# A change to a kernel

A Trainium2 kernel in Tile for eight cores. Each change is traced through the code before it is run; then its result is given, and at the end why.

## The reference

~~~python
import numpy as np
import jax
import jax.numpy as jnp
def _softmax(x, axis=-1):
    return jax.nn.softmax(x, axis=axis)
def _gelu(x):
    return jax.nn.gelu(x, approximate=True)
def _silu(x):
    return jax.nn.silu(x)
def _sigmoid(x):
    return jax.nn.sigmoid(x)
def _layernorm(x, axis=-1, eps=1e-05):
    m = jnp.mean(x, axis=axis, keepdims=True)
    v = jnp.var(x, axis=axis, keepdims=True)
    return (x - m) / jnp.sqrt(v + eps)
def _scatter_add(tgt, idx, src, axis=0):
    return tgt.at[idx].add(src)
def _segment_sum(src, seg, n):
    return jax.ops.segment_sum(src, seg, n)
kernel_name = 'mk_seq_postln_d1_jaxref_r4_e854fa'
def setup_float32(seed: int=0):
    np.random.seed(seed)
    _w = jnp.asarray
    def _L0_attn_setup():
        import jax, jax.numpy as jnp
        import numpy as np
        B, S, D = (2, 512, 256)
        H = 16
        HD = D // H
        def _rope_tables(seq_len, head_dim, dtype):
            pos = jnp.arange(seq_len, dtype=dtype)
            inv = jnp.power(10000.0, -2.0 * jnp.arange(head_dim // 2, dtype=dtype) / head_dim)
            ang = pos[:, None] * inv[None, :]
            cos_pos = jnp.repeat(jnp.cos(ang), 2, axis=-1)
            sin_pos = jnp.repeat(jnp.sin(ang), 2, axis=-1)
            return (cos_pos, sin_pos)
        def _rotate_half_interleaved(x):
            x2 = jnp.stack([-x[..., 1::2], x[..., 0::2]], axis=-1)
            return x2.reshape(x.shape)
        key = jax.random.key(0)
        ks = jax.random.split(key, 4)
        scale = 1.0 / np.sqrt(D)
        return {'hidden_states': jax.random.normal(ks[0], (B, S, D), jnp.float32), 'Wq': jax.random.normal(ks[1], (D, D), jnp.float32) * scale, 'bq': jnp.zeros((D,), jnp.float32), 'Wk': jax.random.normal(ks[2], (D, D), jnp.float32) * scale, 'bk': jnp.zeros((D,), jnp.float32), 'Wv': jax.random.normal(ks[3], (D, D), jnp.float32) * scale, 'bv': jnp.zeros((D,), jnp.float32)}
    _L0_attn_in = _L0_attn_setup()
    def _L0_ffn_setup():
        import jax, jax.numpy as jnp
        import numpy as np
        DIM = 256
        def _reference_tuple_inner(x, W_r, W_k, W_v, mu_r, mu_k):
            B, T, C = x.shape
            x_prev = jnp.concatenate([jnp.zeros((B, 1, C), x.dtype), x[:, :-1, :]], axis=1)
            xr = mu_r * x + (1.0 - mu_r) * x_prev
            xk = mu_k * x + (1.0 - mu_k) * x_prev
            r = jax.nn.sigmoid(jnp.einsum('btc,dc->btd', xr, W_r))
            k = jnp.einsum('btc,dc->btd', xk, W_k)
            k_act = jnp.square(jax.nn.relu(k))
            out = r * jnp.einsum('btc,dc->btd', k_act, W_v)
            new_state = x[:, -1, :]
            return (out, new_state)
        key = jax.random.key(0)
        ks = jax.random.split(key, 6)
        B, T, C = (8, 512, DIM)
        x = jax.random.normal(ks[0], (B, T, C), dtype=jnp.float32)
        s = 1.0 / np.sqrt(C)
        W_r = jax.random.uniform(ks[1], (C, C), jnp.float32, -s, s)
        W_k = jax.random.uniform(ks[2], (C, C), jnp.float32, -s, s)
        W_v = jax.random.uniform(ks[3], (C, C), jnp.float32, -s, s)
        mu_r = jax.random.uniform(ks[4], (C,), jnp.float32)
        mu_k = jax.random.uniform(ks[5], (C,), jnp.float32)
        return {'x': x, 'W_r': W_r, 'W_k': W_k, 'W_v': W_v, 'mu_r': mu_r, 'mu_k': mu_k}
    _L0_ffn_in = _L0_ffn_setup()
    _d = {'L0_attn_hidden_states': _L0_attn_in['hidden_states'], 'L0_attn_Wq': _L0_attn_in['Wq'], 'L0_attn_bq': _L0_attn_in['bq'], 'L0_attn_Wk': _L0_attn_in['Wk'], 'L0_attn_bk': _L0_attn_in['bk'], 'L0_attn_Wv': _L0_attn_in['Wv'], 'L0_attn_bv': _L0_attn_in['bv'], 'L0_ffn_W_r': _L0_ffn_in['W_r'], 'L0_ffn_W_k': _L0_ffn_in['W_k'], 'L0_ffn_W_v': _L0_ffn_in['W_v'], 'L0_ffn_mu_r': _L0_ffn_in['mu_r'], 'L0_ffn_mu_k': _L0_ffn_in['mu_k']}
    _x0 = _d['L0_attn_hidden_states']
    _d['L0_attn_hidden_states'] = jax.random.normal(jax.random.fold_in(jax.random.key(0), 1), (2, 2048, 256), dtype=_x0.dtype)
    del _x0
    return _d
def reference_float32(L0_attn_hidden_states, L0_attn_Wq, L0_attn_bq, L0_attn_Wk, L0_attn_bk, L0_attn_Wv, L0_attn_bv, L0_ffn_W_r, L0_ffn_W_k, L0_ffn_W_v, L0_ffn_mu_r, L0_ffn_mu_k):
    def _L0_attn_ref(hidden_states, Wq, bq, Wk, bk, Wv, bv):
        import jax, jax.numpy as jnp
        import numpy as np
        B, S, D = (2, 512, 256)
        H = 16
        HD = D // H
        def _rope_tables(seq_len, head_dim, dtype):
            pos = jnp.arange(seq_len, dtype=dtype)
            inv = jnp.power(10000.0, -2.0 * jnp.arange(head_dim // 2, dtype=dtype) / head_dim)
            ang = pos[:, None] * inv[None, :]
            cos_pos = jnp.repeat(jnp.cos(ang), 2, axis=-1)
            sin_pos = jnp.repeat(jnp.sin(ang), 2, axis=-1)
            return (cos_pos, sin_pos)
        def _rotate_half_interleaved(x):
            x2 = jnp.stack([-x[..., 1::2], x[..., 0::2]], axis=-1)
            return x2.reshape(x.shape)
        b, s, d = hidden_states.shape
        q = hidden_states @ Wq + bq
        k = hidden_states @ Wk + bk
        v = hidden_states @ Wv + bv
        q = q.reshape(b, s, H, HD).transpose(0, 2, 1, 3)
        k = k.reshape(b, s, H, HD).transpose(0, 2, 1, 3)
        v = v.reshape(b, s, H, HD).transpose(0, 2, 1, 3)
        cos_pos, sin_pos = _rope_tables(s, HD, hidden_states.dtype)
        q = q * cos_pos + _rotate_half_interleaved(q) * sin_pos
        k = k * cos_pos + _rotate_half_interleaved(k) * sin_pos
        scores = jnp.einsum('bhqd,bhkd->bhqk', q, k) / jnp.sqrt(jnp.asarray(HD, hidden_states.dtype))
        probs = jax.nn.softmax(scores, axis=-1)
        ctx = jnp.einsum('bhqk,bhkd->bhqd', probs, v)
        ctx = ctx.transpose(0, 2, 1, 3).reshape(b, s, d)
        return ctx
    def _L0_ffn_ref(x, W_r, W_k, W_v, mu_r, mu_k):
        import jax, jax.numpy as jnp
        import numpy as np
        DIM = 256
        def _reference_tuple_inner(x, W_r, W_k, W_v, mu_r, mu_k):
            B, T, C = x.shape
            x_prev = jnp.concatenate([jnp.zeros((B, 1, C), x.dtype), x[:, :-1, :]], axis=1)
            xr = mu_r * x + (1.0 - mu_r) * x_prev
            xk = mu_k * x + (1.0 - mu_k) * x_prev
            r = jax.nn.sigmoid(jnp.einsum('btc,dc->btd', xr, W_r))
            k = jnp.einsum('btc,dc->btd', xk, W_k)
            k_act = jnp.square(jax.nn.relu(k))
            out = r * jnp.einsum('btc,dc->btd', k_act, W_v)
            new_state = x[:, -1, :]
            return (out, new_state)
        return _reference_tuple_inner(x, W_r, W_k, W_v, mu_r, mu_k)[0]
    x = L0_attn_hidden_states
    x = _layernorm(x + _L0_attn_ref(x, L0_attn_Wq, L0_attn_bq, L0_attn_Wk, L0_attn_bk, L0_attn_Wv, L0_attn_bv), axis=-1)
    x = _layernorm(x + _L0_ffn_ref(x, L0_ffn_W_r, L0_ffn_W_k, L0_ffn_W_v, L0_ffn_mu_r, L0_ffn_mu_k), axis=-1)
    return x
_drawn_inputs = setup_float32
def setup_float32(seed=0):
    import zlib
    import numpy as np
    out = dict(_drawn_inputs(seed))
    spreads = {'L0_attn_bq': (0.0, 0.8), 'L0_attn_bk': (0.0, 0.8), 'L0_attn_bv': (0.0, 0.1)}
    factors = {'L0_ffn_W_r': 3.17, 'L0_ffn_mu_r': 6.415}
    for name, (base, spread) in spreads.items():
        noise = np.random.default_rng([zlib.crc32(name.encode()), seed]).standard_normal(out[name].shape)
        drawn = base * np.exp(spread * noise) if base else spread * noise
        out[name] = jnp.asarray(drawn.astype(out[name].dtype))
    for name, factor in factors.items():
        out[name] = (out[name] * factor).astype(out[name].dtype)
    return out
def setup_inputs():
    return {k: jnp.asarray(v).astype(jnp.bfloat16) for k, v in setup_float32(0).items()}
def reference(**inputs):
    out = reference_float32(**{k: v.astype(jnp.float32) for k, v in inputs.items()})
    return jax.tree.map(lambda v: v.astype(jnp.bfloat16), out)
~~~

## The kernel

This version passes the check below. Parts that the changes do not touch are left out, as marked.

~~~python
import contextlib
import numpy as np
import ml_dtypes
import concourse.bass as bass
import concourse.tile as tile
from concourse import mybir
BF = mybir.dt.bfloat16
F32 = mybir.dt.float32
ACT = mybir.ActivationFunctionType
ALU = mybir.AluOpType
GROUPS = [list(range(8))]
S = 2048
D = 256
NA = 386
# ... lines 15 to 23 left out
def _tables():
# ... lines 25 to 31 left out
    ident = np.eye(128, dtype=np.float32)
# ... lines 33 to 38 left out
    return tab, tabe, mask, np.concatenate([ident, dup, perm], axis=1)
def kernel(tc, ins, outs):
# ... lines 41 to 43 left out
    bf = ml_dtypes.bfloat16
    tab_np, tabe_np, mask_np, const_np = _tables()
    tab_d = nc.inline_tensor(tab_np.astype(bf), name="ropetab")
    tabe_d = nc.inline_tensor(tabe_np.astype(bf), name="ropeext")
    mask_d = nc.inline_tensor(mask_np, name="maskx")
    const_d = nc.inline_tensor(const_np.astype(bf), name="constm")
    PE, AC, DV = mybir.EngineType.PE, mybir.EngineType.Activation, mybir.EngineType.DVE
    with contextlib.ExitStack() as st:
# ... lines 52 to 61 stand in the diff
        wq = cp.tile([128, 2, D], BF, name="wq")
        wkk = cp.tile([128, 2, D], BF, name="wkk")
        wv = cp.tile([128, 2, D], BF, name="wv")
        const = cp.tile([128, 384], BF, name="const")
        brow = [cp.tile([64, 4], BF, name=f"brow{i}") for i in range(2)]
        tabe = cp.tile([128, 2], BF, name="tabe")
        maskx = cp.tile([2, 1], F32, name="maskx")
        xe = cp.tile([2, D], BF, name="xe")
        bvb = cp.tile([128, D], BF, name="bvb")
        mu = cp.tile([128, 2, 2], BF, name="mu")
        wf = {n: cp.tile([128, 2, D], BF, name=n) for n in ("W_r", "W_k", "W_v")}
# ... lines 73 to 91 left out
        nc.sync.dma_start(out=xe[0:1, :], in_=x[0][bass.ds(offs[0] + 127, 1), :])
        nc.sync.dma_start(out=xe[1:2, :], in_=x[0][bass.ds(offs[3] + 511, 1), :])
# ... lines 94 to 99 left out
        ident = const[:, 0:128]
# ... lines 101 to 103 left out
        dummy = cp.tile([128, 512], BF, name="dummy")
        vaug = cp.tile([128, 16, 16, 32], BF, name="vaug")
# ... lines 106 to 108 left out
        xeT = cp.tile([128, 2, 2], BF, name="xeT")
# ... lines 110 to 112 left out
        xbv = cp.tile([128, 4, D], F32, name="xbv")
        xbve = cp.tile([2, D], F32, name="xbve")
        mv1 = cp.tile([128, 4, 2], F32, name="mv1")
        rs1 = cp.tile([128, 4], F32, name="rs1")
        mv2 = cp.tile([128, 3, 2], F32, name="mv2")
        rs2 = cp.tile([128, 3], F32, name="rs2")
        def stack(src, dst, eng):
            eng.tensor_copy(out=dst[..., 0:16], in_=src)
            nd = len(src.shape)
            pat = "p a (i two) -> p a i two" if nd == 3 else "p b a (i two) -> p b a i two"
            s2 = src.rearrange(pat, two=2)
            d2 = dst[..., 16:32].rearrange(pat, two=2)
            eng.tensor_copy(out=d2[..., 0], in_=s2[..., 1])
            eng.tensor_copy(out=d2[..., 1], in_=s2[..., 0])
        def stack_w(n, w, eng, g0, g1):
            for h in range(2) if g1 - g0 > 1 else (slice(0, 2),):
                s = w[:, h, 64 * g0 : 64 * g1]
                d = wst[n][:, h, g0:g1, :]
                if isinstance(h, slice):
                    stack(
                        s.rearrange("p h (a e) -> p h a e", e=16),
                        d.rearrange("p h g (a e) -> p h (g a) e", e=32),
                        eng,
                    )
                else:
                    stack(
                        s.rearrange("p (a e) -> p a e", e=16), d.rearrange("p g (a e) -> p (g a) e", e=32), eng
                    )
        nc.gpsimd.memset(vaug[:, 0:4, :, 16:32], 1.0)
        nc.gpsimd.memset(vaug[:, 4:16, :, 16:32], 1.0)
        nc.gpsimd.memset(mv1[:], 1.0)
        stack_w("q", wq, nc.gpsimd, 1, 4)
        stack_w("k", wkk, nc.gpsimd, 1, 4)
        nc.gpsimd.dma_start(out=bvb[:], in_=ins["L0_attn_bv"][None, :].to_broadcast([128, D]))
        for i, n in enumerate(("mu_r", "mu_k")):
            nc.gpsimd.dma_start(out=mu[:, i, :], in_=ins["L0_ffn_" + n].rearrange("(h p) -> p h", p=128))
        for n in ("W_r", "W_k", "W_v"):
            nc.gpsimd.dma_start(out=wf[n][:], in_=ins["L0_ffn_" + n].rearrange("(h p) d -> p h d", p=128))
        for t in (1, 2, 3, 0):
# ... lines 152 to 171 stand in the diff
                for t in range(4):
                    nc.tensor.transpose(
                        ps[:, h, 128 * t : 128 * t + 128], xs[s][:, t, h * 128 : (h + 1) * 128], ident
                    )
            nc.vector.tensor_copy(out=xT[s][:], in_=ps[:])
        def proj_k(g, s, lo, hi):
            ps = mi([128, hi - lo], F32, "kps")
            for h in range(2):
                nc.tensor.matmul(
                    ps[:], lhsT=wst["k"][:, h, g, :], rhs=xT[s][:, h, lo:hi], start=h == 0, stop=h == 1
                )
            nc.vector.scalar_tensor_tensor(
                out=KT[g][s][:, lo:hi],
                in0=ps[:],
                scalar=bcol[:, 4 + g : 5 + g],
                in1=tab[s][:, lo:hi],
                op0=ALU.add,
                op1=ALU.mult,
            )
        qtmp = {}
        def q_first(g, parts, key):
            n = sum(p[1] for p in parts)
            ps = mi([128, n], F32, "qps")
            t = wk.tile([128, n], BF, tag=f"qt{key}", name="qtmp")
            qtmp[g, key] = t
            lo = 0
            for rhs, m, tb in parts:
                for h in range(2):
                    nc.tensor.matmul(
                        ps[:, lo : lo + m], lhsT=wst["q"][:, h, g, :], rhs=rhs(h), start=h == 0, stop=h == 1
                    )
                lo += m
            lo = 0
            for rhs, m, tb in parts:
                nc.vector.scalar_tensor_tensor(
                    out=t[:, lo : lo + m],
                    in0=ps[:, lo : lo + m],
                    scalar=bcol[:, g : g + 1],
                    in1=tb,
                    op0=ALU.add,
                    op1=ALU.mult,
                )
                lo += m
        def q_second(g, key, dst, eng=None):
            t = qtmp[g, key]
            ps = mi([128, t.shape[1]], F32, "qps2")
            nc.tensor.matmul(ps[:], lhsT=dup, rhs=t[:], start=True, stop=True)
            if eng is nc.scalar:
                nc.scalar.copy(out=dst, in_=ps[:])
            else:
                nc.vector.tensor_copy(out=dst, in_=ps[:])
        def qa1(g):
            q_first(
                g,
                [(lambda h: xT[0][:, h, 128:512], 384, tab[0][:, 128:512]), (lambda h: xeT[:, h, :], 2, tabe[:])],
                "A",
            )
        def qa2(g, eng=None):
            q_second(g, "A", QTA[g][:], eng)
        def qb1(gs):
            ps = mi([128, len(gs), 128], F32, "qbps")
            t = wk.tile([128, len(gs), 128], BF, tag=f"qtB{len(gs)}", name="qtmpB", bufs=1)
            qtmp["B", gs] = t
            for i, g in enumerate(gs):
# ... lines 236 to 239 left out
            for i, g in enumerate(gs):
                nc.vector.scalar_tensor_tensor(
# ... lines 242 to 245 left out
                    op0=ALU.add,
                    op1=ALU.mult,
                )
        def qb2(gs, eng=None):
            ps = mi([128, len(gs) * 128], F32, "qbps2")
            nc.tensor.matmul(
                ps[:], lhsT=dup, rhs=qtmp["B", gs][:].rearrange("p g n -> p (g n)"), start=True, stop=True
            )
            o = QTB[:, gs[0] : gs[-1] + 1, :].rearrange("p g n -> p (g n)")
            if eng is nc.scalar:
# ... lines 256 to 258 left out
        vdone = set()
        def proj_v(t2):
            ps = mi([128, 2, 256], F32, "vps")
# ... lines 262 to 271 left out
            nc.vector.tensor_copy(
                out=vaug[:, 2 * t2 : 2 * t2 + 2, :, 0:16], in_=ps[:].rearrange("p i (a e) -> p i a e", e=16)
            )
            vdone.update((2 * t2, 2 * t2 + 1))
        wT = {}
        def ffn_weights(n, i):
            ps = mi([128, 2, 256], BF, "wps")
            for ch in range(2):
                for dh in range(2):
                    nc.tensor.transpose(
                        ps[:, ch, dh * 128 : dh * 128 + 128], wf[n][:, dh, ch * 128 : ch * 128 + 128], ident
# ... lines 283 to 285 left out
            if i is None:
                wT[n] = t
                return
            cur = cp.tile([128, 2, 256], BF, name=n + "cur")
# ... lines 290 to 293 left out
            nc.gpsimd.tensor_scalar(out=muc[:], in0=mu[:, i, :], scalar1=-1.0, scalar2=1.0, op0=ALU.mult, op1=ALU.add)
            for ch in range(2):
                for o, m in ((cur, muf), (prv, muc)):
                    nc.gpsimd.tensor_scalar(
                        out=o[:, ch, :], in0=t[:, ch, :], scalar1=m[:, ch : ch + 1], scalar2=None, op0=ALU.mult
                    )
            wT[n] = (cur, prv)
        ctxT = {}
        hh = {}
        x1s = {}
        x1T = {"A": cp.tile([128, 2, 385], BF, name="x1TA"), "B": cp.tile([128, 2, 129], BF, name="x1TB")}
        def ln_var(dst, var):
# ... lines 306 to 323 stand in the diff
        def pa_bn(idx, r):
            h2 = hh[idx][:r].rearrange("p a e -> p (a e)")
            bn = wk.tile([128, 6], F32, tag="bn", name="bn")
            nc.vector.bn_stats(out=bn[:r, :], in_=h2)
            nc.vector.bn_aggr(out=mv1[:r, idx, :], in_=bn[:r, :])
        def norm1(idx, r, eng):
            x1 = wk.tile([128, D], BF, tag=f"x1{idx}", name=f"x1{idx}", bufs=1)
            x1s[idx] = x1
            eng.tensor_scalar(
                out=x1[:r, :],
                in0=hh[idx][:r].rearrange("p a e -> p (a e)"),
                scalar1=mv1[:r, idx, 0:1],
                scalar2=rs1[:r, idx : idx + 1],
                op0=ALU.subtract,
                op1=ALU.mult,
            )
        def norm_ext():
# ... lines 341 to 410 stand in the diff
        eB = cp.tile([128, 8, D], BF, name="eB")
        def gather(src, dst):
            with tc.collective(replica_groups=GROUPS, shared_outs=[dst], sems=1) as cc:
                (recv,) = cc.sems
                inc = cc.remote_dma_broadcast_einops(dst, src, remote_sem=recv, repeat="R p f -> S p R f")
                cc.wait_inc(recv, inc, acquire=[dst])
        ov = out.rearrange("b (c t p) d -> p (b c) t d", c=4, t=4, p=128)
        W = {"A": NA, "B": 128}
        groups = [[[("B", 0, k, h) for k in ks] for h in range(3)] for ks in ((0,), (1, 2, 3))]
        banks = [[("B", 0, k, 3) for k in range(4)]]
        banks += [[("A", g, k, h)] for g in range(4) for k in range(16) for h in range(4)]
        a_end = 2 + (len(banks) - 1) // 3
        groups += [banks[i : i + 3] for i in range(0, len(banks), 3)]
        banks = [
            [("B", g, k, h) for k in range(k0, k0 + 4)]
            for g in range(4)
# ... lines 427 to 443 stand in the diff
                    if u >= len(units):
                        continue
                    blk, g, k, h = units[u]
                    n = W[blk]
                    p = slice(32 * h, 32 * h + 32)
                    s, t = divmod(k, 4)
                    nc.tensor.matmul(
                        sc[:, b, u * n : u * n + n],
                        lhsT=KT[g][s][p, t * 128 : t * 128 + 128],
                        rhs=QTA[g][p, :] if blk == "A" else QTB[p, g, :],
# ... lines 454 to 456 left out
        def expo(i):
            if i < 3:
                pt = cp.tile([128, 3, 512], BF, name=f"ptx{i}")
            else:
                pt = pp.tile([128, 3, 512], BF, tag="pt", name="pt")
            pts[i] = pt
            b = 0
            while b < len(groups[i]):
                w = len(groups[i][b]) * W[groups[i][b][0][0]]
                e = b
                while e < len(groups[i]) and len(groups[i][e]) * W[groups[i][e][0][0]] == w:
                    e += 1
                nc.scalar.activation(out=pt[:, b:e, 0:w], in_=scs[i][:, b:e, 0:w], func=ACT.Exp, scale=0.25)
                b = e
        pend = []
        def av_add(i):
            for u in range(4):
# ... lines 474 to 508 stand in the diff
            m = g1 - g0
            ps = mi([128, m, 128], BF, "cpsB")
            for g in range(g0, g1):
                nc.tensor.transpose(ps[:, g - g0, :], ctxT["B", g][:], ident)
            v = ps[:].rearrange("p g (a e) -> p (g a) e", e=32)
            rd = wk.tile([128, 4 * m], F32, tag=f"rdB{i}", name="rd", bufs=1)
            nc.vector.reciprocal(out=rd[:], in_=v[:, :, 16])
            o = hb[:, 4 * g0 : 4 * g1, :]
            nc.vector.tensor_tensor(
                out=o, in0=v[:, :, 0:16], in1=rd[:].unsqueeze(2).to_broadcast([128, 4 * m, 16]), op=ALU.mult
            )
            o2 = o.rearrange("p a e -> p (a e)")
            nc.vector.tensor_tensor(out=o2, in0=o2, in1=xbv[:, 0, 64 * g0 : 64 * g1], op=ALU.add)
            nc.vector.bn_stats(out=bnb[:, i, :], in_=o2)
        feed, pre = {}, {}
        def at(slot, *fns):
            feed.setdefault(slot, []).extend(fns)
        def act(slot, *fns):
            pre.setdefault(slot, []).extend(fns)
# ... lines 528 to 536 left out
        for i, f in enumerate(early):
            at(2 + i, f)
        AV0 = 2 + len(early)
        at(AV0 - 1, end_early)
        later = []
        for g in range(1, 4):
            later += [lambda g=g: qa1(g), lambda g=g: qa2(g)] + [K(g, s) for s in range(4)]
        later += [lambda: qb1((1, 2, 3)), lambda: qb2((1, 2, 3))]
        for n, i in (("W_r", 0), ("W_k", 1), ("W_v", None)):
            later.append(lambda n=n, i=i: ffn_weights(n, i))
        for i, f in enumerate(later):
# ... lines 548 to 591 stand in the diff
            stack_w("q", wq, nc.vector, 0, 1)
# ... lines 593 to 605 stand in the diff
                        p0[:, 1 + i, 0:128], lhsT=wst[n][:, h, 0, :], rhs=xT[0][:, h, 0:128], start=h == 0, stop=h == 1
                    )
                nc.tensor.matmul(bps[:, 4 * i : 4 * i + 4], lhsT=perm, rhs=brow[i][:], start=True, stop=True)
                nc.vector.tensor_copy(out=bcol[:, 4 * i : 4 * i + 4], in_=bps[:, 4 * i : 4 * i + 4])
            qb0 = cp.tile([128, 128], BF, name="qb0")
            for o, b, c in ((qb0[:], 1, 0), (KT[0][0][:, 0:128], 2, 4)):
                nc.vector.scalar_tensor_tensor(
                    out=o,
                    in0=p0[:, b, 0:128],
                    scalar=bcol[:, c : c + 1],
                    in1=tab[0][:, 0:128],
                    op0=ALU.add,
                    op1=ALU.mult,
                )
            for h in range(2):
                for t in range(1, 4):
# ... lines 622 to 642 stand in the diff
                    f()
# ... lines 644 to 656 stand in the diff
            nc.vector.bn_aggr(out=mvb[:], in_=bnb[:].rearrange("p a b -> p (a b)"))
            ln_var(rsb[:], mvb[:, 1:2])
            ln_rs(rsb[:])
# ... lines 660 to 681 stand in the diff
~~~

## The check

Each version is built for the chip and then run in the instruction-level simulator with its race detector on. The run must end, and the outputs must be finite and agree with the reference within bounds. A version can fail by a data race, a semaphore race, a deadlock, NaN or inf, wrong values, a read of memory that it has not written, or a refusal by the build. The simulator fills memory that was never written with NaN and refuses most reads of bytes that still belong to an earlier tile. Tile gives a tile its slot at its first write; tiles of one tag take their slots in the order in which the code first writes them, while other ready work may be reordered; a deadlock over slots is found when the kernel is built.

## Change 1, to the kernel above

~~~diff
--- before.py
+++ after.py
@@ -52,10 +52,9 @@
         cp = st.enter_context(tc.sbuf_pool(name="cp", bufs=1))
         pp = st.enter_context(tc.sbuf_pool(name="pp", bufs=18))
         wk = st.enter_context(tc.sbuf_pool(name="wk", bufs=2))
+        ps_sc = st.enter_context(tc.psum_pool(name="ps_sc", bufs=2))
         ps_av = st.enter_context(tc.psum_pool(name="ps_av", bufs=1))
         ps_mi = st.enter_context(tc.psum_pool(name="ps_mi", bufs=1))
-        first_sc = st.enter_context(contextlib.ExitStack())
-        ps_sc = first_sc.enter_context(tc.psum_pool(name="ps_sc", bufs=2))
         pid = nc.sync.partition_id()
         xs = [cp.tile([128, 4, D], BF, name=f"xs{s}") for s in range(4)]
         tab = [cp.tile([128, 512], BF, name=f"tab{s}") for s in range(4)]
@@ -152,20 +151,15 @@
             nc.gpsimd.tensor_add(out=xbv[:, t, :], in0=xs[0][:, t, :], in1=bvb[:])
         nc.gpsimd.tensor_add(out=xbve[:], in0=xe[:], in1=bvb[0:2, :])
         spare = [None]
-        extra = []
         def mi(shape, dt, name):
-            if extra:
-                extra.append(extra.pop(0))
-                if extra[-1] is not None:
-                    return extra[-1].tile(shape, dt, tag="m2", name=name)
             if spare[0]:
                 spare[0] *= -1
                 if spare[0] > 0:
                     return ps_av.tile(shape, dt, tag="av", name=name)
             return ps_mi.tile(shape, dt, tag="mi", name=name)
-        def warm(ps, n, w=512):
+        def warm(ps, n, w=512, start=True):
             for _ in range(n):
-                nc.tensor.matmul(ps[:, 0:w], lhsT=dummy[:, 0:128], rhs=dummy[:, 0:w], start=True, stop=True)
+                nc.tensor.matmul(ps[:, 0:w], lhsT=dummy[:, 0:128], rhs=dummy[:, 0:w], start=start, stop=True)
         def transpose_slab(s):
             ps = mi([128, 2, 512], BF, "tps")
             for h in range(2):
@@ -306,18 +300,22 @@
             nc.scalar.activation(out=dst, in_=var, func=ACT.Ln, bias=eps[: dst.shape[0], :])
         def ln_rs(dst):
             nc.scalar.activation(out=dst, in_=dst, func=ACT.Exp, scale=-0.5)
-        def pa_t(lo, r, idx):
-            ps = mi([128, 4, 128], BF, "cps")
-            for g in range(4):
-                nc.tensor.transpose(ps[:r, g, :], ctxT["A", g][:, lo : lo + r], ident)
-            v = ps[:r].rearrange("p g (a e) -> p (g a) e", e=32)
-            rd = wk.tile([128, 16], F32, tag="rd", name="rd")
-            nc.vector.reciprocal(out=rd[:r, :], in_=v[:, :, 16])
-            t = wk.tile([128, 16, 16], F32, tag=f"hh{idx}", name=f"hh{idx}", bufs=1)
-            hh[idx] = t
-            nc.vector.tensor_tensor(
-                out=t[:r], in0=v[:, :, 0:16], in1=rd[:r, :].unsqueeze(2).to_broadcast([r, 16, 16]), op=ALU.mult
-            )
+        def pa_t(parts):
+            ps = mi([128, len(parts), 512], BF, "cps")
+            for i, (lo, r, idx) in enumerate(parts):
+                for g in range(4):
+                    nc.tensor.transpose(
+                        ps[:r, i, 128 * g : 128 * g + 128], ctxT["A", g][:, lo : lo + r], ident
+                    )
+            for i, (lo, r, idx) in enumerate(parts):
+                v = ps[:r, i, :].rearrange("p (a e) -> p a e", e=32)
+                rd = wk.tile([128, 16], F32, tag="rd", name="rd")
+                nc.vector.reciprocal(out=rd[:r, :], in_=v[:, :, 16])
+                t = wk.tile([128, 16, 16], F32, tag=f"hh{idx}", name=f"hh{idx}", bufs=1)
+                hh[idx] = t
+                nc.vector.tensor_tensor(
+                    out=t[:r], in0=v[:, :, 0:16], in1=rd[:r, :].unsqueeze(2).to_broadcast([r, 16, 16]), op=ALU.mult
+                )
         def pa_add(idx, r, resid, eng):
             h2 = hh[idx][:r].rearrange("p a e -> p (a e)")
             eng.tensor_tensor(out=h2, in0=h2, in1=resid, op=ALU.add)
@@ -341,70 +339,75 @@
             norm1(3, 2, nc.vector)
             x1 = x1s[3]
             nc.vector.tensor_scalar(out=x1[0:2, :], in0=x1[0:2, :], scalar1=maskx[:], scalar2=None, op0=ALU.mult)
-        def px_ext():
-            x1 = x1s[3]
-            ps = mi([128, 2, 2], BF, "xps")
-            for h in range(2):
-                nc.tensor.transpose(ps[:, h, :], x1[0:2, h * 128 : h * 128 + 128], ident[0:2, 0:2])
-            nc.vector.tensor_copy(out=x1T["A"][:, :, 0:1], in_=ps[:, :, 0:1])
-            nc.vector.tensor_copy(out=x1T["B"][:, :, 0:1], in_=ps[:, :, 1:2])
-        def px(blk, j, x1):
+        def px_a():
+            ps = mi([128, 2, 386], BF, "xps")
+            for h in range(2):
+                c = slice(h * 128, h * 128 + 128)
+                nc.tensor.transpose(ps[:, h, 384:386], x1s[3][0:2, c], ident[0:2, 0:2])
+                for j in range(3):
+                    nc.tensor.transpose(ps[:, h, 128 * j : 128 * j + 128], x1s[j][:, c], ident)
+            nc.vector.tensor_copy(out=x1T["A"][:, :, 1:385], in_=ps[:, :, 0:384])
+            nc.vector.tensor_copy(out=x1T["A"][:, :, 0:1], in_=ps[:, :, 384:385])
+            nc.vector.tensor_copy(out=x1T["B"][:, :, 0:1], in_=ps[:, :, 385:386])
+        def px_b(x1):
             ps = mi([128, 2, 128], BF, "xps")
             for h in range(2):
                 nc.tensor.transpose(ps[:, h, :], x1[:, h * 128 : h * 128 + 128], ident)
-            nc.vector.tensor_copy(out=x1T[blk][:, :, 1 + 128 * j : 129 + 128 * j], in_=ps[:])
+            nc.vector.tensor_copy(out=x1T["B"][:, :, 1:129], in_=ps[:])
         def mixed(blk, j, n):
             xt = x1T[blk]
             return [(wT[n][0], h, xt[:, h, 1 + 128 * j : 129 + 128 * j]) for h in range(2)] + [
                 (wT[n][1], h, xt[:, h, 128 * j : 128 * j + 128]) for h in range(2)
             ]
-        rps, es, kps, krs, kas, ys = {}, {}, {}, {}, {}, {}
-        def r_mm(blk, j):
-            ps = mi([128, 256], F32, "rps")
+        def r_mm(ps, blk, j):
             for i, (w, h, a) in enumerate(mixed(blk, j, "W_r")):
-                nc.tensor.matmul(ps[:], lhsT=a, rhs=w[:, h, :], start=i == 0, stop=i == 3)
-            rps[blk, j] = ps
-        def r_exp(blk, j):
-            e = wk.tile([128, D], F32, tag=f"e{j}", name="e", bufs=1)
-            nc.scalar.activation(out=e[:], in_=rps[blk, j][:], func=ACT.Exp, scale=-1.0)
-            es[blk, j] = e
-        def r_add(blk, j, eng):
-            e = es[blk, j]
-            eng.tensor_scalar(out=e[:], in0=e[:], scalar1=1e30, scalar2=1.0, op0=ALU.min, op1=ALU.add)
-        def r_rec(blk, j, i):
-            e = es[blk, j][:, 128 * i : 128 * i + 128]
-            nc.vector.reciprocal(out=e, in_=e)
-        def k_mm(blk, j):
-            ps = mi([128, 2, 128], F32, "kps2")
+                nc.tensor.matmul(ps, lhsT=a, rhs=w[:, h, :], start=i == 0, stop=i == 3)
+        def k_mm(ps, blk, j):
             for dh in range(2):
                 for i, (w, h, a) in enumerate(mixed(blk, j, "W_k")):
                     nc.tensor.matmul(
-                        ps[:, dh, :], lhsT=w[:, h, dh * 128 : dh * 128 + 128], rhs=a, start=i == 0, stop=i == 3
-                    )
-            kr = wk.tile([128, 2, 128], BF, tag=f"kr{j}", name="kr", bufs=1)
-            nc.vector.tensor_scalar(out=kr[:], in0=ps[:], scalar1=0.0, scalar2=None, op0=ALU.max)
-            krs[blk, j] = kr
-        def k_sq(blk, j, eng):
-            ka = wk.tile([128, 2, 128], BF, tag=f"ka{j}", name="ka", bufs=1)
-            kr = krs[blk, j]
-            eng.tensor_tensor(out=ka[:], in0=kr[:], in1=kr[:], op=ALU.mult)
-            kas[blk, j] = ka
-        def v_mm(blk, j):
-            ps = mi([128, 256], F32, "vps2")
-            for h in range(2):
-                nc.tensor.matmul(ps[:], lhsT=kas[blk, j][:, h, :], rhs=wT["W_v"][:, h, :], start=h == 0, stop=h == 1)
-            y = wk.tile([128, D], F32, tag=f"y{blk}{j}", name=f"y{blk}{j}", bufs=1)
-            ys[blk, j] = y
-            nc.vector.tensor_tensor(out=y[:], in0=ps[:], in1=es[blk, j][:], op=ALU.mult)
-        def y_add(blk, j, x1, eng):
-            y = ys[blk, j]
-            eng.tensor_tensor(out=y[:], in0=y[:], in1=x1[:], op=ALU.add)
-        def y_bn(blk, j, mv):
+                        ps[:, 128 * dh : 128 * dh + 128],
+                        lhsT=w[:, h, dh * 128 : dh * 128 + 128],
+                        rhs=a,
+                        start=i == 0,
+                        stop=i == 3,
+                    )
+        def v_mm(ps, ka):
+            for h in range(2):
+                nc.tensor.matmul(
+                    ps, lhsT=ka[:, 128 * h : 128 * h + 128], rhs=wT["W_v"][:, h, :], start=h == 0, stop=h == 1
+                )
+        def add_bn(y, x1, mv, eng):
+            eng.tensor_tensor(out=y, in0=y, in1=x1[:], op=ALU.add)
             bn = wk.tile([128, 6], F32, tag="bn", name="bn")
-            nc.vector.bn_stats(out=bn[:], in_=ys[blk, j][:])
-            nc.vector.bn_aggr(out=mv, in_=bn[:])
+            return lambda: (nc.vector.bn_stats(out=bn[:], in_=y), nc.vector.bn_aggr(out=mv, in_=bn[:]))
+        eR = cp.tile([128, 3, D], F32, name="eR")
+        kR = cp.tile([128, 3, D], BF, name="kR")
+        kA = cp.tile([128, 3, D], BF, name="kA")
+        yT = cp.tile([128, 3, D], F32, name="yT")
+        bank = {}
+        def get(key, dt=F32):
+            bank[key] = mi([128, 2, 256], dt, key)
+        def sig_exp(key, i0, i1, j0):
+            nc.scalar.activation(
+                out=eR[:, j0 : j0 + i1 - i0, :], in_=bank[key][:, i0:i1, :], func=ACT.Exp, scale=-1.0
+            )
+        def sig_add(j0, j1):
+            e = eR[:, j0:j1, :]
+            nc.vector.tensor_scalar(out=e, in0=e, scalar1=1e30, scalar2=1.0, op0=ALU.min, op1=ALU.add)
+        def sig_rec(j, i):
+            e = eR[:, j, 128 * i : 128 * i + 128]
+            nc.vector.reciprocal(out=e, in_=e)
+        def relu(key, i0, i1, j0):
+            nc.vector.tensor_scalar(
+                out=kR[:, j0 : j0 + i1 - i0, :], in0=bank[key][:, i0:i1, :], scalar1=0.0, scalar2=None, op0=ALU.max
+            )
+        def square(j, eng):
+            eng.tensor_tensor(out=kA[:, j, :], in0=kR[:, j, :], in1=kR[:, j, :], op=ALU.mult)
+        def gate(key, i, j):
+            nc.vector.tensor_tensor(out=yT[:, j, :], in0=bank[key][:, i, :], in1=eR[:, j, :], op=ALU.mult)
         def final_norm(dst, y, mv, rs, eng):
-            eng.tensor_scalar(out=dst, in0=y[:], scalar1=mv, scalar2=rs, op0=ALU.subtract, op1=ALU.mult)
+            eng.tensor_scalar(out=dst, in0=y, scalar1=mv, scalar2=rs, op0=ALU.subtract, op1=ALU.mult)
         yA = cp.tile([128, 3, D], BF, name="yA")
         yB = cp.tile([128, D], BF, name="yB")
         eA = cp.tile([128, 8, 3, D], BF, name="eA")
@@ -427,17 +430,11 @@
             for k0 in range(4 if g == 0 else 0, 16, 4)
             for h in range(4)
         ]
-        groups += [banks[i : i + 2] for i in range(0, len(banks), 2)]
-        banked = {"sc": ps_sc}
+        groups += [banks[i : i + 3] for i in range(0, len(banks), 3)]
         scs, pts, avs = {}, {}, {}
         avB = []
         def scores(i):
-            if i == a_end + 1:
-                first_sc.close()
-                banked["sc"] = st.enter_context(tc.psum_pool(name="ps_s2", bufs=2))
-                m2 = st.enter_context(tc.psum_pool(name="ps_m2", bufs=2))
-                extra.extend([None, m2, m2])
-            sc = banked["sc"].tile([128, 3 if i <= a_end else 2, 512], F32, tag="sc", name="sc")
+            sc = ps_sc.tile([128, 3, 512], F32, tag="sc", name="sc")
             scs[i] = sc
             for u in range(4):
                 for b, units in enumerate(groups[i]):
@@ -474,35 +471,47 @@
                 for b, units in enumerate(groups[i]):
                     if u < len(units):
                         pend.append((units[u], i, b, u))
-            pend.sort(key=lambda q: q[0][:2])
-        def av_burst(cap=99):
+            pend.sort(key=lambda q: q[0] if q[0][0] == "B" else q[0][:2])
+        def idle(n):
+            g = pend[0][0][1] if pend else 0
+            if pend and pend[0][0][0] == "B" and pend[0][0][2] > 0:
+                for _ in range(n):
+                    nc.tensor.matmul(
+                        avs["B", g], lhsT=dummy[:, 0:128], rhs=dummy[:, 0:128], start=False, stop=False
+                    )
+        def av_burst(last=False):
             if not pend:
                 return
             cur = pend[0][0][:2]
             if cur[0] == "B" and ("A", 3) not in ctxT:
                 return
-            cap *= 4 if cur[0] == "B" else 1
-            while pend and cap and pend[0][0][:2] == cur and pend[0][0][2] in vdone:
-                (blk, g, k, h), gi, b, u = pend.pop(0)
-                cap -= 1
-                n = W[blk]
-                if blk == "A" and (blk, g) not in avs:
-                    avs[blk, g] = ps_av.tile([128, n], F32, tag="av", name="av")
-                if blk == "B":
-                    if not avB:
-                        avB.append(ps_av.tile([128, 4, 128], F32, tag="av", name="avB"))
-                    avs[blk, g] = avB[0][:, g, :]
-                nc.tensor.matmul(
-                    avs[blk, g][32 * h : 32 * h + 32, :],
-                    lhsT=vaug[:, k, 4 * g + h, :],
-                    rhs=pts[gi][:, b, u * n : u * n + n],
-                    start=k == 0,
-                    stop=k == 15,
-                )
-                if k == 15 and h == 3:
-                    t = cp.tile([128, n], BF, name=f"ctxT{blk}{g}")
-                    nc.vector.tensor_copy(out=t[:], in_=avs[blk, g][:])
-                    ctxT[blk, g] = t
+            left = 6 if cur[0] == "A" else 16
+            busy = True if cur[0] == "A" else None
+            while pend and left and pend[0][0][:2] == cur and pend[0][0][2] in vdone:
+                if cur[0] == "B" and not last and [q[0][2:] for q in pend[:4]] != [(pend[0][0][2], h) for h in range(4)]:
+                    break
+                for (blk, g, k, h), gi, b, u in [pend.pop(0) for _ in range(4 if cur[0] == "B" else 1)]:
+                    left -= 1
+                    n = W[blk]
+                    if blk == "A" and (blk, g) not in avs:
+                        avs[blk, g] = ps_av.tile([128, n], F32, tag="av", name="av")
+                    if blk == "B":
+                        if not avB:
+                            avB.append(ps_av.tile([128, 4, 128], F32, tag="av", name="avB"))
+                        avs[blk, g] = avB[0][:, g % 2, :]
+                    nc.tensor.matmul(
+                        avs[blk, g][32 * h : 32 * h + 32, :],
+                        lhsT=vaug[:, k, 4 * g + h, :],
+                        rhs=pts[gi][:, b, u * n : u * n + n],
+                        start=k == 0,
+                        stop=k == 15,
+                    )
+                    if k == 15 and h == 3:
+                        t = cp.tile([128, n], BF, name=f"ctxT{blk}{g}")
+                        nc.vector.tensor_copy(out=t[:], in_=avs[blk, g][:])
+                        ctxT[blk, g] = t
+                        busy = True
+            return busy
         hb = cp.tile([128, 16, 16], F32, name="hb")
         bnb = cp.tile([128, 2, 6], F32, name="bnb")
         def pb(g0, g1, i):
@@ -548,44 +557,49 @@
             at(AV0 + 1 + 2 * i, f)
         Z = a_end + 1
         VE, PO = nc.vector, nc.gpsimd
-        at(Z + 1, lambda: pa_t(384, 2, 3), lambda: pa_add(3, 2, xbve[:], PO))
+        T_A = [(384, 2, 3), (0, 128, 0), (128, 128, 1), (256, 128, 2)]
+        at(Z + 1, lambda: pa_t(T_A[:2]), lambda: pa_add(3, 2, xbve[:], PO), lambda: pa_add(0, 128, xbv[:, 1, :], PO))
+        at(Z + 2, lambda: pa_t(T_A[2:]))
+        for j in (1, 2):
+            at(Z + 2, lambda j=j: pa_add(j, 128, xbv[:, j + 1, :], PO))
+        at(Z + 2, lambda: pa_bn(3, 2))
+        at(Z + 3, lambda: pa_bn(0, 128))
+        at(Z + 4, lambda: pa_bn(1, 128), lambda: pa_bn(2, 128))
+        act(Z + 6, lambda: ln_var(rs1[:], mv1[:, :, 1]))
+        act(Z + 7, lambda: ln_rs(rs1[:]))
+        at(Z + 7, norm_ext)
         for j in range(3):
-            at(Z + 1 + j, lambda j=j: pa_t(128 * j, 128, j), lambda j=j: pa_add(j, 128, xbv[:, j + 1, :], PO))
-        at(Z + 2, lambda: pa_bn(3, 2))
-        for j in range(3):
-            at(Z + 3 + j, lambda j=j: pa_bn(j, 128))
-        act(Z + 7, lambda: ln_var(rs1[:], mv1[:, :, 1]))
-        act(Z + 8, lambda: ln_rs(rs1[:]))
-        at(Z + 8, norm_ext)
-        for j in range(3):
-            at(Z + 8, lambda j=j: norm1(j, 128, VE))
-        at(Z + 10, px_ext, lambda: px("A", 0, x1s[0]))
-        at(Z + 11, lambda: px("A", 1, x1s[1]), lambda: px("A", 2, x1s[2]))
-        at(Z + 12, lambda: r_mm("A", 0))
-        at(Z + 13, lambda: r_mm("A", 1), lambda: k_mm("A", 0), lambda: k_sq("A", 0, PO))
-        act(Z + 14, lambda: r_exp("A", 0))
-        at(Z + 14, lambda: r_add("A", 0, VE), lambda: r_rec("A", 0, 0))
-        at(Z + 14, lambda: r_mm("A", 2))
-        act(Z + 15, lambda: r_exp("A", 1))
-        at(Z + 15, lambda: k_mm("A", 1), lambda: k_sq("A", 1, PO), lambda: r_rec("A", 0, 1))
-        act(Z + 16, lambda: r_exp("A", 2))
-        at(Z + 16, lambda: k_mm("A", 2), lambda: k_sq("A", 2, PO))
-        at(Z + 16, lambda: r_add("A", 1, VE), lambda: r_rec("A", 1, 0))
-        at(Z + 18, lambda: v_mm("A", 0), lambda: y_add("A", 0, x1s[0], PO), lambda: r_rec("A", 1, 1))
-        at(Z + 19, lambda: v_mm("A", 1), lambda: y_add("A", 1, x1s[1], PO), lambda: y_bn("A", 0, mv2[:, 0, :]))
-        at(Z + 19, lambda: r_add("A", 2, VE), lambda: r_rec("A", 2, 0), lambda: r_rec("A", 2, 1))
-        at(Z + 20, lambda: v_mm("A", 2), lambda: y_add("A", 2, x1s[2], PO), lambda: y_bn("A", 1, mv2[:, 1, :]))
-        at(Z + 22, lambda: y_bn("A", 2, mv2[:, 2, :]))
-        act(Z + 25, lambda: ln_var(rs2[:], mv2[:, :, 1]))
-        act(Z + 26, lambda: ln_rs(rs2[:]))
+            at(Z + 7, lambda j=j: norm1(j, 128, VE))
+        at(Z + 9, px_a)
+        at(Z + 10, lambda: get("r01"), lambda: r_mm(bank["r01"][:, 0, :], "A", 0))
+        at(Z + 11, lambda: r_mm(bank["r01"][:, 1, :], "A", 1))
+        act(Z + 12, lambda: sig_exp("r01", 0, 2, 0))
+        at(Z + 12, lambda: sig_add(0, 2), lambda: sig_rec(0, 0), lambda: sig_rec(0, 1))
+        at(Z + 12, lambda: get("k01"), lambda: k_mm(bank["k01"][:, 0, :], "A", 0))
+        at(Z + 13, lambda: k_mm(bank["k01"][:, 1, :], "A", 1), lambda: relu("k01", 0, 2, 0))
+        at(Z + 13, lambda: square(0, PO), lambda: square(1, PO), lambda: sig_rec(1, 0), lambda: sig_rec(1, 1))
+        at(Z + 14, lambda: get("rk"), lambda: r_mm(bank["rk"][:, 0, :], "A", 2))
+        at(Z + 15, lambda: k_mm(bank["rk"][:, 1, :], "A", 2), lambda: relu("rk", 1, 2, 2), lambda: square(2, PO))
+        act(Z + 16, lambda: sig_exp("rk", 0, 1, 2))
+        at(Z + 16, lambda: get("v01"), lambda: v_mm(bank["v01"][:, 0, :], kA[:, 0, :]))
+        at(Z + 16, lambda: v_mm(bank["v01"][:, 1, :], kA[:, 1, :]), lambda: gate("v01", 0, 0), lambda: gate("v01", 1, 1))
+        bns = []
+        for j in range(2):
+            at(Z + 16, lambda j=j: bns.append(add_bn(yT[:, j, :], x1s[j], mv2[:, j, :], PO)))
+        at(Z + 16, lambda: sig_add(2, 3), lambda: sig_rec(2, 0), lambda: sig_rec(2, 1))
+        at(Z + 17, lambda: get("v2"), lambda: v_mm(bank["v2"][:, 0, :], kA[:, 2, :]), lambda: gate("v2", 0, 2))
+        at(Z + 17, lambda: bns.append(add_bn(yT[:, 2, :], x1s[2], mv2[:, 2, :], VE)), lambda: bns[0](), lambda: bns[1]())
+        at(Z + 17, lambda: bns[2]())
+        act(Z + 19, lambda: ln_var(rs2[:], mv2[:, :, 1]))
+        act(Z + 20, lambda: ln_rs(rs2[:]))
         def finish_a():
             for j in range(3):
-                final_norm(yA[:, j, :], ys["A", j], mv2[:, j, 0:1], rs2[:, j : j + 1], VE)
+                final_norm(yA[:, j, :], yT[:, j, :], mv2[:, j, 0:1], rs2[:, j : j + 1], VE)
             gather(yA[:].rearrange("p t d -> p (t d)"), eA[:].rearrange("p r t d -> p r (t d)"))
             for t in range(3):
                 nc.sync.dma_start(out=ov[:, :, t + 1, :], in_=eA[:, :, t, :])
-        at(Z + 26, finish_a)
-        at(Z + 28, lambda: pb(0, 3, 0))
+        at(Z + 18, lambda: pb(0, 3, 0))
+        at(Z + 20, finish_a)
         with tc.manual_schedule(engines={PE, AC, DV}):
             nc.vector.memset(dummy[:], 0.0)
             nc.vector.memset(eps[:], 1e-5)
@@ -593,13 +607,13 @@
             stack_w("k", wkk, nc.vector, 0, 1)
             p0 = ps_sc.tile([128, 3, 512], F32, tag="sc", name="p0")
             p1 = ps_sc.tile([128, 3, 1024], BF, tag="sc", name="p1")
-            warm(p1[:, 0, :].bitcast(F32), 8)
+            warm(p1[:, 0, :].bitcast(F32), 7)
             tv = p0[:, 0, 0:128].bitcast(BF).rearrange("p (h n) -> p h n", h=2)
             for h in range(2):
                 nc.tensor.transpose(tv[:, h, :], xs[0][:, 0, h * 128 : (h + 1) * 128], ident)
             nc.vector.tensor_copy(out=xT[0][:, :, 0:128], in_=tv)
             warm(p1[:, 0, :].bitcast(F32), 1)
-            bps = ps_av.tile([128, 8], F32, tag="av", name="bps")
+            bps = ps_av.tile([128, 512], F32, tag="av", name="bps")
             for i, n in ((0, "q"), (1, "k")):
                 for h in range(2):
                     nc.tensor.matmul(
@@ -622,21 +636,23 @@
                     nc.tensor.transpose(
                         p1[:, h, 128 * t : 128 * t + 128], xs[0][:, t, h * 128 : (h + 1) * 128], ident
                     )
+            for h in range(2):
+                nc.tensor.transpose(p1[:, 2, 2 * h : 2 * h + 2], xe[:, h * 128 : (h + 1) * 128], ident[0:2, 0:2])
             qp = ps_mi.tile([128, 128], F32, tag="mi", name="qp")
             nc.tensor.matmul(qp[:], lhsT=dup, rhs=qb0[:], start=True, stop=True)
             nc.scalar.copy(out=QTB[:, 0, :], in_=qp[:])
             for h in range(2):
                 nc.vector.tensor_copy(out=xT[0][:, h, 128:512], in_=p1[:, h, 128:512])
+            nc.vector.tensor_copy(out=xeT[:].rearrange("p h n -> p (h n)"), in_=p1[:, 2, 0:4])
+            warm(bps, 1)
             scores(0)
-            for h in range(2):
-                nc.tensor.transpose(p1[:, 2, 2 * h : 2 * h + 2], xe[:, h * 128 : (h + 1) * 128], ident[0:2, 0:2])
+            warm(bps, 2)
+            expo(0)
             spare[0] = -1
+            qa1(0)
             proj_k(0, 0, 128, 512)
-            nc.vector.tensor_copy(out=xeT[:].rearrange("p h n -> p (h n)"), in_=p1[:, 2, 0:4])
-            qa1(0)
-            expo(0)
+            qa2(0, nc.scalar)
             scores(1)
-            qa2(0)
             av_add(0)
             for i in range(1, len(groups)):
                 for f in pre.get(i, ()):
@@ -644,13 +660,14 @@
                 expo(i)
                 if i + 1 < len(groups):
                     scores(i + 1)
-                if i > AV0:
-                    av_burst(6)
+                busy = i <= AV0 or av_burst()
                 av_add(i)
                 for f in feed.get(i, ()):
                     f()
+                if busy is None:
+                    idle(4)
             while pend:
-                av_burst()
+                av_burst(True)
             pb(3, 4, 1)
             mvb = cp.tile([128, 2], F32, name="mvb")
             rsb = cp.tile([128, 1], F32, name="rsb")
@@ -660,22 +677,29 @@
             x1b = cp.tile([128, D], BF, name="x1b")
             h2 = hb[:].rearrange("p a e -> p (a e)")
             final_norm(x1b[:], h2, mvb[:, 0:1], rsb[:], VE)
-            px("B", 0, x1b)
-            r_mm("B", 0)
-            r_exp("B", 0)
-            e = es["B", 0]
+            px_b(x1b)
+            p0 = ps_sc.tile([128, 3, 512], F32, tag="sc", name="pr")
+            p1 = ps_sc.tile([128, 3, 512], F32, tag="sc", name="pk")
+            e = cp.tile([128, D], F32, name="eB1")
+            kr = cp.tile([128, D], BF, name="krB")
+            ka = cp.tile([128, D], BF, name="kaB")
+            y = cp.tile([128, D], F32, name="yB1")
+            r_mm(p0[:, 0, 0:256], "B", 0)
+            nc.scalar.activation(out=e[:], in_=p0[:, 0, 0:256], func=ACT.Exp, scale=-1.0)
             VE.tensor_scalar(out=e[:], in0=e[:], scalar1=1e18, scalar2=None, op0=ALU.min)
             nc.scalar.activation(out=e[:], in_=e[:], func=ACT.Ln, bias=1.0)
             nc.scalar.activation(out=e[:], in_=e[:], func=ACT.Exp, scale=-1.0)
-            k_mm("B", 0)
-            k_sq("B", 0, VE)
+            k_mm(p1[:, 0, 0:256], "B", 0)
+            VE.tensor_scalar(out=kr[:], in0=p1[:, 0, 0:256], scalar1=0.0, scalar2=None, op0=ALU.max)
+            VE.tensor_tensor(out=ka[:], in0=kr[:], in1=kr[:], op=ALU.mult)
             mvc = cp.tile([128, 2], F32, name="mvc")
             rsc = cp.tile([128, 1], F32, name="rsc")
-            v_mm("B", 0)
-            y_add("B", 0, x1b, VE)
-            y_bn("B", 0, mvc[:])
+            pv = mi([128, 256], F32, "pv")
+            v_mm(pv[:], ka)
+            VE.tensor_tensor(out=y[:], in0=pv[:], in1=e[:], op=ALU.mult)
+            add_bn(y[:], x1b, mvc[:], VE)()
             ln_var(rsc[:], mvc[:, 1:2])
             ln_rs(rsc[:])
-            final_norm(yB[:], ys["B", 0], mvc[:, 0:1], rsc[:], VE)
+            final_norm(yB[:], y[:], mvc[:, 0:1], rsc[:], VE)
         gather(yB[:], eB[:])
         nc.sync.dma_start(out=ov[:, :, 0, :], in_=eB[:])
~~~

### Trace

1. The hunks in order.
- Pools: `ps_sc` opens first and stays open; `first_sc` goes.
- `mi` loses `extra`; `warm` gains `start`.
- `pa_t` takes a list and puts up to two parts in one "mi" tile.
- `px_a`/`px_b` replace `px_ext`/`px`. The FFN helpers write into banks held in `bank` and into `eR`, `kR`, `kA`, `yT`.
- The late B banks are grouped by 3, not 2; `scores` always takes `[128, 3, 512]`.
- `pend` gets a new sort key; `idle` is new; `av_burst` takes B in fours and uses `avB[0][:, g % 2, :]`.
- The slot table from Z on is rewritten.
- In the prologue `bps` becomes `[128, 512]`, the `xe` transposes move up, and `qa1`/`qa2` move.
- In the loop, `idle` follows the feed. The tail uses two `ps_sc` tiles.

2. PSUM room. `ps_sc` is 2 slots of three 2 KiB banks, 6 banks; `ps_av` and `ps_mi` are 1 each. The total is 8, which the Trainium skill's PSUM page gives per partition. `px_a` uses 2 × 386 × 2 = 1544 bytes and each `pa_t` pair 2048 bytes, so both fit one bank.

3. Prologue. Can `scores(0)` get a slot? `p0` and `p1` hold both. The last readers of `p0` are the two `scalar_tensor_tensor` that write `qb0` and `KT[0][0]`, issued earlier. `p1` must be free before `scores(1)`; its last readers, the `xT[0]` copies and the `xeT` copy, now stand before `scores(0)`. `warm(bps, ...)` overwrites the bias columns only after `bcol` was copied from them, and later nothing reads `bps`. The first `mi` after `spare[0] = -1` takes the "av" slot, after `bps`'s last use. `xeT` is written before `qa1(0)` reads it. This closes.

4. Does `avB[0][:, g % 2, :]` let g=2 damage g=0? The sort orders B units by (g, k, h), and banks are produced in g order, so g=2 starts after g=1's k=15. `ctxT["B", 0]` was copied well before, and the copy's read precedes the new write. A `start` clears bits over bank × quadrant, as the PSUM page warns, but only one B group is open at a time. Each h lands in its own quadrant, because the output rows are `32 * h`.

5. `idle` adds zero (`dummy` is memset to 0.0) with `start=False`. The write is harmless where the bits are set and the columns belong to the open group. It needs `pend[0]` to be B with k>0. Batches of four h mean that k=0 has then been issued in all four quadrants, so the bits are set and `avs["B", g]` exists. While A is still running, a B head is ("B", 0, 0, 0), k=0, which skips it. This closes.

6. The group count, by hand. The first list gives groups 0 and 1. `banks` then holds 1 + 4·16·4 = 257 entries; in threes that is 86 groups, indices 2 to 87. The formula agrees: `a_end` = 2 + 256 // 3 = 87, so `Z = a_end + 1` = 88.
The late B banks: g=0 has k0 = 4, 8, 12 with four h, 12 banks; g=1, 2, 3 have 16 each; 60 in all. In threes that is 20 groups, indices 88 to 107. So `len(groups)` is 108. In the earlier code it was 30 groups, 88 to 117.

7. Does the last slot of the new table exist? The loop is `for i in range(1, len(groups))`, so i ends at 107 = Z + 19. The earlier table ended at Z + 28 = 116 against a last index of 117. The new table has `act(Z + 19, lambda: ln_var(rs2[:], mv2[:, :, 1]))`, slot 107, which runs. Then come `act(Z + 20, lambda: ln_rs(rs2[:]))` and `at(Z + 20, finish_a)`, slot 108, which no trip reaches. Is slot 108 picked up elsewhere? `pre` and `feed` are read only by `pre.get(i, ())` and `feed.get(i, ())` inside that loop. After it stand `while pend:`, `av_burst(True)`, `pb(3, 4, 1)` and the B tail, printed without a gap, and none of them reads `feed`. `at` and `act` only store at the number given. The left-out lines 528 to 536 come between `act` and the use of `early`; they cannot be seen, and nothing printed suggests a remap.

8. Consequence of step 7. `finish_a` holds the only `final_norm` into `yA`, the only gather into `eA`, and the only stores `nc.sync.dma_start(out=ov[:, :, t + 1, :], in_=eA[:, :, t, :])`. Only `ov[:, :, 0, :]` is stored, from `eB`. With t=4 in `ov`, three quarters of the rows of `out` are never written, on every schedule. `yA` and `eA` have no other use, so no instruction reads unwritten tile bytes. The absent collective is absent on all cores alike, so no wait is left without its increment.

9. Remaining places: the "mi" slot, one buffer. `r01` is last read by the exp in `pre` at Z + 12, before `k01` is first written in that slot's feed. `k01` is last read by `relu` at Z + 13, before `rk`. `rk` is last read by `sig_exp` in `pre` at Z + 16, before `v01`. `v01` is read by both gates in that feed before `v2` at Z + 17, and `v2` before `pb` at Z + 18. PE, ACT and DVE are held to code order, so no cycle appears.

10. Is `pb(0, 3, 0)` at slot 106 fed? By slots: g=0 k 0–3 goes at 89, then 90, 91 and 92 finish g=0. Slot 93 finds only three h and breaks. 94, 95 and 96 do k 0–11 of g=1; 97 breaks and 98 finishes it. 99 and 100 do k 0–7 of g=2, 101 breaks, 102 and 103 finish. `ctxT["B", 2]` exists at 103. `pa_t` at 89 needs `ctxT["A", 3]`: with six units a burst against three produced, the A backlog should end at 88. GpSimd's rewritten work (`square`, the first two `yT` adds) touches SBUF only, so no PSUM rule is broken. The three `bn` tiles are first written by their own `bn_stats`, in order, over two slots.

11. Weighing. The scheduling, bank and accumulation questions close. One certain fault remains: slot Z + 20 = 108 lies past the last trip, so the whole A result is never gathered or stored. Nothing refuses to build or hangs over work that was never emitted. The run should therefore end with unwritten rows of `out`. The simulator fills such memory with NaN, so the finiteness check should meet NaN first; if the output buffer started as zeros it would be wrong values instead. The forecast is NaN in the output.

Verdict before the run: it produces NaN or inf (chance of passing: 4 in 100).

### Result

The version gave wrong values.

~~~text
AssertionError: relative error 8.660277e-01 > 2e-2
assert 0.8660276723161577 < 0.02
~~~

## Trying a fix

Steps 7 and 8 found this fault. The 8.660277e-01 in the message is nearly sqrt(3/4), the error of three missing output quarters, so `eB` is sound. A repair must place `ln_rs` and `finish_a` within slot Z + 19, with `ln_var` before them.

~~~diff
--- before.py
+++ after.py
@@ -591,6 +591,6 @@
         at(Z + 17, lambda: bns.append(add_bn(yT[:, 2, :], x1s[2], mv2[:, 2, :], VE)), lambda: bns[0](), lambda: bns[1]())
         at(Z + 17, lambda: bns[2]())
-        act(Z + 19, lambda: ln_var(rs2[:], mv2[:, :, 1]))
-        act(Z + 20, lambda: ln_rs(rs2[:]))
+        act(Z + 18, lambda: ln_var(rs2[:], mv2[:, :, 1]))
+        act(Z + 19, lambda: ln_rs(rs2[:]))
         def finish_a():
             for j in range(3):
@@ -600,5 +600,5 @@
                 nc.sync.dma_start(out=ov[:, :, t + 1, :], in_=eA[:, :, t, :])
         at(Z + 18, lambda: pb(0, 3, 0))
-        at(Z + 20, finish_a)
+        at(Z + 19, finish_a)
         with tc.manual_schedule(engines={PE, AC, DV}):
             nc.vector.memset(dummy[:], 0.0)
~~~

Slot 107 is the last trip, so `ln_rs` and `finish_a` are now emitted. `mv2` is complete in the feed of slot 105, before `ln_var` at 106, and `ln_rs` stands in `pre` before `finish_a` in the feed of 107. No tile or slot is added. The risk is a fault in the A path, such as in `px_a` or the shared banks, whose values were never stored until now; its printed indices and bank lifetimes agree, so passing is likely. Chance of passing: 90 in 100.

The patched version passed the check.

The pass confirms that the A result is now stored and correct within the bounds; the patched version was not run on a chip. The patch cures the fault. It gives up one slot between the last statistics into `mv2` and `ln_var`. "A repair must place" says too much: the leftover callbacks could also be run once after the loop. The three moved callbacks were tested only together.

## Why change 1 failed

The rule comes from the code: `at` and `act` store a callback under any number, and one stored past the last index of `range(1, len(groups))` is dropped silently. Before the change the late B banks went in twos, so the last index was 117 and the table's last slot, Z + 28, was 116. A chip would be harmed too, since the stores are absent from the program.

The trace in hindsight. Steps 6 to 8 reached the cause, and their counts hold. The false step is step 11, which says "The simulator fills such memory with NaN, so the finiteness check should meet NaN first". It carried the rule for memory never written over to the `out` buffer, and the result shows that those rows did not read as NaN.

Step 8 had itself noted that "no instruction reads unwritten tile bytes", so no NaN could come from an unwritten tile. Only the initial content of `out` was left to decide between NaN and wrong values, and no printed line sets that content. The result points to finite, likely zero, rows.

The printed code did show that three of four `t` rows are missing, and the trace had found no source of NaN in the rows that are stored. That made wrong values at least as strong a reading. Step 11 named this alternative and ranked it second.

To carry over. When a change regroups work and so shortens a loop that dispatches callbacks by slot number, recompute the last index and check every slot against it, the output stores above all. Do not assume that output rows never stored will read as NaN.
